# A change to a kernel

A Trainium2 kernel in raw Bass. Each change is traced through the code before it is run; then its result is given, and at the end why.

## The inputs

From the reference program:

~~~python
kernel_name = 'mk_gnn_resnorm_d4_gnn_r64_9af2a5'
~~~

The reference program's inputs, by name, type and shape:

~~~text
x: float32 [10000, 512]
src: int32 [2500]
dst: int32 [2500]
edge_attr_20: float32 [2500, 20]
edge_attr_4: float32 [2500, 4]
edge_attr_64: float32 [2500, 64]
edge_weight: float32 [2500]
L0_gnn_W1: float32 [1088, 512]
L0_gnn_b1: float32 [512]
L0_gnn_W2: float32 [512, 512]
L0_gnn_b2: float32 [512]
L0_gnn_W3: float32 [1024, 512]
L0_gnn_b3: float32 [512]
L0_gnn_W4: float32 [512, 512]
L0_gnn_b4: float32 [512]
L0_gnn_gamma: float32 [512]
L0_gnn_beta: float32 [512]
L1_gnn_W_l: float32 [512, 512]
L1_gnn_b_l: float32 [512]
L1_gnn_W_r: float32 [512, 512]
L1_gnn_gamma: float32 [512]
L1_gnn_beta: float32 [512]
L2_gnn_w_in2f_s: float32 [128, 32]
L2_gnn_w_in2f_v: float32 [128, 32]
L2_gnn_W1: float32 [20, 32]
L2_gnn_b1: float32 [32]
L2_gnn_W2: float32 [32, 192]
L2_gnn_b2: float32 [192]
L2_gnn_w_f2o1_s: float32 [64, 128]
L2_gnn_w_f2o1_v: float32 [64, 128]
L2_gnn_w_f2o2_s: float32 [128, 128]
L2_gnn_w_f2o2_v: float32 [128, 128]
L3_gnn_W: float32 [512, 1536]
~~~

## The kernel

This version passes the check below. Parts that the changes do not touch are left out, as marked.

~~~python
from contextlib import ExitStack, contextmanager
import numpy as np
import concourse.bass as bass
from concourse import mybir
F32 = mybir.dt.float32
I32 = mybir.dt.int32
ALU = mybir.AluOpType
ACT = mybir.ActivationFunctionType
AX_X = mybir.AxisListType.X
P = 128
N = 10000
D = 512
KB = D // P
E = 2500
EDGE_TILES = -(-E // P)
LAST_START = E - P
# ... lines 17 to 22 stand in the diff
EDGE64, EDGE20 = 64, 20
F = 32
B = 128
HEADS = 8
HD = D // HEADS
ATT = D + HEADS
LN_EPS = 1e-5
PLAIN_BUFS = 0
PAIRS = NODE_TILES // 2
STATE = ATT + HEADS
LOG2 = 0.6931471805599453
BIG = 3.0e38
ACT_SET = "natural_log_exp_and_others"
# ... lines 36 to 38 left out
def at_rows(index_column):
    return bass.IndirectOffsetOnAxis(ap=index_column, axis=0)
def message_phase(nc, k):
    with phase(nc, "m_") as (sb, ps, sem), ExitStack() as ctx:
# ... lines 43 to 48 left out
        x_in = sb("x_in", [P, 2, 2, D])
        xT = sb("xT", [P, 2, 2, KB, D])
# ... lines 51 to 54 left out
        msg = sb("msg", [P, 2, D])
        tile_sum = sb("tile_sum", [P, 2, D])
        p_T = [ps(f"p_T{i}", [P, D]) for i in range(2)]
        p_H = [ps(f"p_H{i}", [P, D]) for i in range(3)]
        p_F = ps("p_F", [P, D])
        p_C = ps("p_C", [P, D])
        p_S = ps("p_S", [P, D])
        PARTS, FILLS = 4, 10
        COUNTS = (3, 3, 2, 2, 3, 3, 0, 0)
        row_i = sb("row_i", [P, E], I32)
        col_f = sb("col_f", [P, 2, EDGE_TILES])
# ... lines 66 to 69 left out
        earlier = sb("earlier", [P, P])
        dummy_i, dummy_f = sb("dummy_i", [P, 1], I32), sb("dummy_f", [P, 1])
# ... lines 72 to 78 left out
        rows_in, cols_in, b3_in, filt_in, sum0_set = (
            sem("rows_in"), sem("cols_in"), sem("b3_in"), sem("filt_in"), sem("sum0_set"))
# ... lines 81 to 83 left out
        w_in, w2_in, w3_in, small_in = sem("w1_in"), sem("w2_in"), sem("w3_in"), sem("small_in")
        gathered = [sem(f"gathered{i}") for i in range(2)]
        turned, turned_out = sem("turned"), sem("turned_out")
        pre, h_done, low_done, exp_done, den_done, hid_done = (
            sem("pre"), sem("h"), sem("low"), sem("exp"), sem("den"), sem("hid"))
        c_done, c_out, s_done, s_out, scattered = (
# ... lines 90 to 177 left out
            def turn(t):
                pe.wait_ge(gathered[t % 2], 32 * (t // 2 + 1))
                for s in range(2):
                    if 2 * t + s >= 2:
                        pe.wait_ge(turned_out, 2 * t + s - 1)
                    for c in range(KB):
                        last = pe.transpose(p_T[s][:, c * P:(c + 1) * P], x_in[:, t % 2, s, c * P:(c + 1) * P],
                                            k.ident[:, :])
                    last.then_inc(turned, 1)
            def tile_sums(n):
                pe.wait_ge(c_out, n + 1)
                if n >= 1:
                    pe.wait_ge(s_out, n)
                pe.matmul(p_S[:, :], k.same_dst[:, n, :], msg[:, n % 2, :], start=True, stop=True
                          ).then_inc(s_done, 1)
# ... lines 193 to 271 left out
            def sum_out(n):
                act.wait_ge(s_done, n + 1)
                if n == 0:
                    act.wait_ge(sum0_set, 16 * FILLS)
                if n >= 2:
                    act.wait_ge(scattered, 16 * (n - 1))
                nc.scalar.activation(tile_sum[:, n % 2, :], p_S[:, :], ACT.Copy).then_inc(s_out, 1)
# ... lines 279 to 329 left out
        def _(dve):
# ... lines 331 to 342 left out
            def step(ins):
                n[0] += 1
                ins.then_inc(v, 1)
                dve.wait_ge(v, n[0])
# ... lines 347 to 411 left out
            for layer, g, q in slots:
                if g < GROUPS:
# ... lines 414 to 417 left out
                    nc.vector.tensor_scalar(h[:, c % 2, :], p_H[c % 3][:, :], -2.0 if layer else 1.0,
                                            bias[:, layer, q:q + 1], ALU.mult, ALU.add).then_inc(h_done, 1)
# ... lines 420 to 428 left out
                    for _ in range(COUNTS[c % STEPS]):
                        count(counts)
# ... lines 431 to 439 left out
            for part in range(1, PARTS):
                step(nc.vector.tensor_tensor(degree[:, 0, :], degree[:, 0, :], degree[:, part, :], ALU.add))
            step(nc.vector.reciprocal(k.inv_degree[:, :], degree[:, 0, :]))
            step(nc.vector.tensor_copy(k.share[:, :], k.inv_degree[:, :]))
            step(nc.vector.memset(k.share[0:OVERLAP, EDGE_TILES - 1:EDGE_TILES], 0.0))
# ... lines 445 to 449 left out
        def sem(name):
            sems.append(nc.alloc_semaphore(prefix + name))
            return sems[-1]
# ... lines 453 to 456 left out
def row_scale(pool, k, var, mean, tmp, rstd, shift, done, base, norms=1):
    factor, add = (1.0, LN_EPS) if norms == 1 else (1.0 + LN_EPS + LN_EPS ** 2, LN_EPS ** 3)
    nc = k.nc
    pool.sem_inc(k.passed_pool, 1)
    nc.gpsimd.tensor_scalar(tmp, var, factor, add, ALU.mult, ALU.add).then_inc(done, 1)
    pool.wait_ge(done, base + 1)
    nc.gpsimd.tensor_tensor(rstd, tmp, k.minus_half[:, 0:1], ALU.pow).then_inc(done, 1)
    pool.wait_ge(done, base + 2)
# ... lines 465 to 470 stand in the diff
        xT, x, z, h, low, den, u, uT = (two("xT", (P, KB, P)), two("x"), two("z"), two("h"),
                                        two("low"), two("den"), two("u"), two("uT", (P, KB, P)))
        xb, y, yn, yg, xbeta, zz, x1, x1T, p_row, p_sq = (
            two("xb"), two("y"), two("yn"), two("yg"), two("xbeta"), two("zz"), two("x1"),
            two("x1T", (P, KB, P)), two("p"), two("psq"))
# ... lines 476 to 478 left out
        empty = sb("empty", [P, STATE])
        p_h, p_o, p_p = ([ps(f"p_{n}{i}", [P, D]) for i in range(2)] for n in "hop")
        p_uT, p_xT = ps("p_uT", [P, D]), ps("p_xT", [P, D])
        xT_in, x_in, z_in, x1_out, p_out = ([sem(f"{n}{i}") for i in range(2)]
                                            for n in ("xT_in", "x_in", "z_in", "x1_out", "p_out"))
        h_pre, h_done, low_done, exp_done, den_done, u_done, u_turned, uT_done = (
            sem(n) for n in ("h_pre", "h_done", "low", "exp", "den", "u", "u_turned", "uT"))
        o_done, xb_done, y_done, st_done, mv_done, sc_done, yn_done, xbeta_done, yg_done, zz_done = (
            sem(n) for n in ("o", "xb", "y", "st", "mv", "sc", "yn", "xbeta", "yg", "zz"))
        st2_done, mv2_done, sc2_done, x1_done, x1_turned, x1T_done, p_done, row_done, sq_done, acc_done = (
# ... lines 489 to 506 stand in the diff
        def rows(table, i):
            return table[bass.ds(i * P, P), :]
        block = ctx.enter_context(nc.Block())
        @block.sync
        def _(sp):
            def load(i, b):
                if not isinstance(i, int) or i >= 2:
                    sp.wait_ge(h_pre, i - 1)
                sp.dma_start(xT[b][:, :, :], k.xT[bass.ds(i * P, P), :].rearrange("p (c n) -> p c n", c=KB)
                             ).then_inc(xT_in[b], 16)
                if not isinstance(i, int) or i >= 2:
                    sp.wait_ge(h_done, i - 1)
                sp.dma_start(z[b][:, :], rows(k.sum0, i)).then_inc(z_in[b], 16)
            def load_x(i, b):
                if not isinstance(i, int) or i >= 2:
                    sp.wait_ge(xbeta_done, i - 1)
                    sp.wait_ge(xb_done, i - 1)
                sp.dma_start(x[b][:, :], rows(k.x, i)).then_inc(x_in[b], 16)
            sp.wait_ge(filled, 2)
            def store_x1(i, b):
                sp.wait_ge(x1_done, i + 1)
                sp.dma_start(rows(k.x1, i), x1[b][:, :]).then_inc(x1_out[b], 16)
            def store_p(i, b):
                sp.wait_ge(row_done, i + 1)
                sp.dma_start(rows(k.p, i), p_row[b][:, :]).then_inc(p_out[b], 16)
            def fill(i, b):
# ... lines 533 to 542 stand in the diff
            def product(out, lhsT, w, done):
                for c in range(KB):
                    last = nc.tensor.matmul(out[:, :], lhsT[:, c, :], w[:, c, :], start=(c == 0), stop=(c == KB - 1))
                last.then_inc(done, 1)
            def transposes(out, row, done):
                for c in range(KB):
                    last = nc.tensor.transpose(out[:, c * P:(c + 1) * P], row[:, c * P:(c + 1) * P], k.ident[:, :])
                last.then_inc(done, 1)
            def first(i):
                return isinstance(i, int) and i < 2
            def turn_x1(i, b):
                pe.wait_ge(x1_done, i + 1)
                if not isinstance(i, int) or i >= 1:
                    pe.wait_ge(x1T_done, i)
                transposes(p_xT, x1[b], x1_turned)
            def hidden(i, b):
# ... lines 559 to 561 left out
                product(p_h[b], xT[b], k.w3a, h_pre)
            def turn_u(i, b):
                pe.wait_ge(u_done, i + 1)
                if not isinstance(i, int) or i >= 1:
                    pe.wait_ge(uT_done, i)
                transposes(p_uT, u[b], u_turned)
            def root(i, b):
                pe.wait_ge(x1T_done, i + 1)
                if isinstance(i, int) and i == 0:
# ... lines 571 to 575 left out
            def output(i, b):
                pe.wait_ge(uT_done, i + 1)
                if isinstance(i, int) and i == 0:
# ... lines 579 to 584 left out
        def _(act):
            first = lambda i: isinstance(i, int) and i < 2
# ... lines 587 to 597 left out
            def normalise_y(i, b):
# ... lines 599 to 601 left out
                nc.scalar.activation(yn[b][:, :], y[b][:, :], ACT.Identity, bias=small[b][:, 0, 2:3],
                                     scale=small[b][:, 0, 1:2]).then_inc(yn_done, 1)
            def u_turned_out(i, b):
# ... lines 605 to 607 left out
                nc.scalar.activation(uT[b][:, :, :], p_uT[:, :].rearrange("p (c n) -> p c n", c=KB), ACT.Copy,
                                     scale=-2.0).then_inc(uT_done, 1)
# ... lines 610 to 620 left out
            def normalise_x1(i, b):
# ... lines 622 to 625 left out
                nc.scalar.activation(x1[b][:, :], zz[b][:, :], ACT.Identity, bias=small[b][:, 1, 2:3],
                                     scale=small[b][:, 1, 1:2]).then_inc(x1_done, 1)
# ... lines 628 to 637 left out
        def _(dve):
# ... lines 639 to 674 left out
            def second_norm(i, b):
# ... lines 676 to 685 left out
                dve.sem_inc(k.passed_dve, 1)
                nc.vector.bn_aggr(mv[b][:, 1, :], stats[b][:, 1, :]).then_inc(mv2_done, 1)
            def finish_u(i, b):
# ... lines 689 to 691 left out
                nc.vector.scalar_tensor_tensor(out=u[b][:, :], in0=den[b][:, :], scalar=0.5, in1=h[b][:, :],
                                               op0=ALU.subtract, op1=ALU.mult).then_inc(u_done, 1)
# ... lines 694 to 697 left out
        def _(pool):
            first = lambda i: isinstance(i, int) and i < 2
            nc.gpsimd.memset(empty[:, 0:ATT], 0.0).then_inc(filled, 1)
            nc.gpsimd.memset(empty[:, ATT:STATE], -BIG).then_inc(filled, 1)
            pool.wait_ge(rows_in, 48)
            def add_beta(i, b):
                pool.wait_ge(x_in[b], landed(i, b))
                if not first(i):
                    pool.wait_ge(zz_done, i - 1)
                nc.gpsimd.tensor_tensor(xbeta[b][:, :], x[b][:, :], beta_row[:, :], ALU.add).then_inc(xbeta_done, 1)
# ... lines 708 to 713 left out
            def add_b4(i, b):
                pool.wait_ge(x_in[b], landed(i, b))
                if not first(i):
                    pool.wait_ge(y_done, i - 1)
                nc.gpsimd.tensor_tensor(xb[b][:, :], x[b][:, :], b4_row[:, :], ALU.add).then_inc(xb_done, 1)
# ... lines 719 to 724 left out
                pool.wait_ge(mv2_done, i + 1)
                if not first(i):
                    pool.wait_ge(x1_done, i - 1)
                row_scale(pool, k, mv[b][:, 1, 1:2], mv[b][:, 1, 0:1], small[b][:, 1, 0:1], small[b][:, 1, 1:2],
                          small[b][:, 1, 2:3], sc2_done, 3 * i)
# ... lines 730 to 846 stand in the diff
                nc.vector.scalar_tensor_tensor(out=k.column_acc[:, part, :], in0=rows, scalar=factor,
# ... lines 848 to 892 stand in the diff
    sem = lambda name: k.tail.enter_context(nc.semaphore("pair_" + name))
    two = lambda name, shape: [sb(f"{name}{i}", shape) for i in range(2)]
    k.pair_p, k.pair_x1, k.pair_rows = (two(n, [P, 2, D]) for n in ("p", "x1", "rows"))
    k.pair_stats, k.pair_mv = two("stats", [P, 2, 6]), two("mv", [P, 2, 2])
    k.pair_neg, k.pair_rstd, k.pair_shift = (two(n, [P, 2]) for n in ("neg", "rstd", "shift"))
# ... lines 898 to 901 left out
    k.pair_scaled, k.pair_shifted, k.pair_leaky, k.pair_y, k.pair_st, k.pair_moments, k.pair_ready, k.pair_sc, k.pair_out = (
        sem(n) for n in ("scaled", "shifted", "leaky", "y", "st", "moments", "ready", "sc", "out"))
def norm_factors(norms):
    return (1.0, LN_EPS) if norms == 1 else (1.0 + LN_EPS + LN_EPS ** 2, LN_EPS ** 3)
# ... lines 906 to 908 left out
def reciprocal_deviation(nc, k, act, var, neg_mean, rstd, shift, done, base, norms=1):
    n = var.shape[-1]
    col = 0 if norms == 1 else 1
    nc.scalar.activation(rstd, var, ACT.Ln, bias=k.eps[:, col:col + 1], scale=norm_factors(norms)[0]).then_inc(done, 1)
    act.wait_ge(done, base + 1)
    nc.scalar.activation(rstd, rstd, ACT.Exp, scale=-0.5).then_inc(done, 1)
    act.wait_ge(done, base + 2)
    for i in range(n):
        nc.scalar.activation(shift[:, i:i + 1], neg_mean[:, i:i + 1], ACT.Copy, scale=rstd[:, i:i + 1]).then_inc(done, 1)
    act.wait_ge(done, base + 2 + n)
# ... lines 919 to 922 left out
def pair_load(nc, k, sp, j):
    b, rows = j % 2, slice(j * 2 * P, (j + 1) * 2 * P)
    if j >= 2:
        sp.wait_ge(k.pair_y, j - 1)
    sp.dma_start(k.pair_p[b][:, :, :], k.p[rows, :].rearrange("(p a) d -> p a d", a=2)).then_inc(k.pair_p_in[b], 16)
    sp.dma_start(k.pair_x1[b][:, :, :], k.x1[rows, :].rearrange("(p a) d -> p a d", a=2)).then_inc(k.pair_x1_in[b], 16)
def pair_store(nc, k, sp, j):
    b, rows = j % 2, slice(j * 2 * P, (j + 1) * 2 * P)
    sp.wait_ge(k.pair_out, 2 * (j + 1))
    sp.dma_start(k.out[rows, :].rearrange("(p a) d -> p a d", a=2), k.pair_rows[b][:, :, :]).then_inc(k.pair_gone[b], 16)
def pair_leaky(nc, k, dve, j):
    b = j % 2
    a = k.pair_p[b][:, :, :]
    wide = lambda row: row[:, :].rearrange("p (a d) -> p a d", a=1).to_broadcast([P, 2, D])
# ... lines 937 to 959 left out
def pair_normalise(nc, k, act, j):
# ... lines 961 to 964 left out
    for s in range(2):
        row = k.pair_rows[b][:, s, :]
        nc.scalar.activation(row, row, ACT.Identity, bias=k.pair_shift[b][:, s:s + 1],
                             scale=k.pair_rstd[b][:, s:s + 1]).then_inc(k.pair_out, 1)
def edge_rows_phase(nc, k):
    tail_buffers(nc, k)
    with phase(nc, "e_") as (sb, ps, sem), ExitStack() as ctx:
        T = EDGE_TILES
# ... lines 973 to 978 left out
        edge, part, tile_sum = ([sb(f"{n}{i}", [P, w]) for i in range(2)]
                                for n, w in (("edge", 8 * F), ("part", 3 * F), ("tile_sum", 8 * F)))
        p_T, p_F, p_S = ([ps(f"p_{n}{i}", [P, D]) for i in range(2)] for n in "TFS")
        w_in = sem("w_in")
        other_in = [sem(f"other_in{i}") for i in range(4)]
        dst_scaled, src_scaled, shifted, leaky, y_done, st, mv_done, ready, sc, x2_done = (
            sem(n) for n in ("dst_scaled", "src_scaled", "shifted", "leaky", "y", "st", "mv", "ready", "sc", "x2"))
        turned, turned_out, feat, s_part, v_part, dot, edge_done, s_done, s_out, scattered = (
            sem(n) for n in ("turned", "turned_out", "feat", "s_part", "v_part", "dot", "edge", "s_done", "s_out", "scat"))
# ... lines 988 to 1097 left out
            def sum_out(t):
                act.wait_ge(s_done, t + 1)
                if t >= 2:
                    act.wait_ge(scattered, 16 * (t - 1))
                nc.scalar.activation(tile_sum[t % 2][:, :], p_S[t % 2][:, 0:8 * F], ACT.Copy).then_inc(s_out, 1)
# ... lines 1103 to 1112 left out
            def turn(t):
                pe.wait_ge(x2_done, 2 * t + 1)
                if t >= 2:
                    pe.wait_ge(turned_out, t - 1)
                x2 = k.dst_rows_sb[:, t, :]
                vector = x2[:, B:].rearrange("p (b c) -> p c b", c=3)
                for c in range(4):
                    last = nc.tensor.transpose(p_T[t % 2][:, c * P:(c + 1) * P],
                                               x2[:, 0:B] if c == 0 else vector[:, c - 1, :], k.ident[:, :])
                last.then_inc(turned, 1)
# ... lines 1123 to 1130 left out
            def tile_sums(t):
                pe.wait_ge(s_part, t + 1)
                pe.wait_ge(v_part, t + 1)
                pe.wait_ge(edge_done, t + 1)
                if t >= 2:
                    pe.wait_ge(s_out, t - 1)
                nc.tensor.matmul(p_S[t % 2][:, 0:8 * F], k.same_src[:, t, :], edge[t % 2][:, :], start=True, stop=True
                                 ).then_inc(s_done, 1)
# ... lines 1139 to 1149 left out
def values_phase(nc, k):
    with phase(nc, "f_") as (sb, ps, sem), ExitStack() as ctx:
        T, AHEAD, STEPS = EDGE_TILES, 6, EDGE_TILES + 4
        w1s, w1v, w2s, w2v = sb("w1s", [2 * F, B]), sb("w1v", [2 * F, B]), sb("w2s", [B, B]), sb("w2v", [B, B])
        sums = [sb(f"sums{i}", [P, 8 * F]) for i in range(AHEAD)]
        sumT = [sb(f"sumT{i}", [2 * F, 4, P]) for i in range(2)]
# ... lines 1156 to 1166 left out
        away, scoresT = sb("away", [P, P]), sb("scoresT", [HEADS, P])
        less, both = sb("less", [P, HEADS]), sb("both", [P, HEADS, HD + 1])
        old = [sb(f"old{i}", [P, STATE + HEADS]) for i in range(2)]
        new, part = sb("new", [P, STATE]), sb("part", [P, HEADS, HD + 1])
        fall, factor = sb("fall", [P, 2, HEADS]), sb("factor", [P, 2, HEADS])
        p_T = [ps(f"p_T{i}", [P, D]) for i in range(2)]
        p_O, p_R, p_qv, p_k = (ps("p_" + n, [P, D]) for n in ("O", "R", "qv", "k"))
        p_S = ps("p_S", [P, 2, D])
        w_in, w2_scaled = sem("w_in"), sem("w2_scaled")
        sums_in = [sem(f"sums_in{i}") for i in range(AHEAD)]
        turned, turned_out, first_done, first_out, logs_done, pos_done, ssp_done, second_done, y_done = (
            sem(n) for n in ("turned", "turned_out", "first", "first_out", "logs", "pos", "ssp", "second", "y"))
        st, mv_done, ready, sc, x3_done = (sem(n) for n in ("st", "mv", "ready", "sc", "x3"))
# ... lines 1180 to 1183 left out
        weighed, v_done, vw_done, s_done, old_in, new_top, fall_done, factors, scaled, part_done, merged, gone = (
            sem(n) for n in ("weighed", "v_done", "vw", "s_done", "old_in", "new_top", "fall", "factors", "scaled",
                             "part", "merged", "gone"))
# ... lines 1187 to 1256 left out
        def _(pe):
            def turn_sums(t, s):
# ... lines 1259 to 1262 left out
                for c in range(4):
                    last = nc.tensor.transpose(p_T[n % 2][0:2 * F, c * P:(c + 1) * P],
                                               sums[u % AHEAD][:, c * 2 * F:(c + 1) * 2 * F], k.ident[:, :])
                last.then_inc(turned, 1)
            def turn_x3(t, s):
# ... lines 1268 to 1271 left out
                for c in range(KB):
                    last = nc.tensor.transpose(p_T[n % 2][:, c * P:(c + 1) * P],
# ... lines 1274 to 1283 left out
            def second(t, s):
# ... lines 1285 to 1292 left out
                for c in range(4):
                    last = nc.tensor.matmul(p_R[:, 0:B] if c == 0 else vector[:, c - 1, :],
# ... lines 1295 to 1297 left out
            def product(out, xT, w, done):
                for c in range(KB):
                    last = nc.tensor.matmul(out[:, :], xT[:, c, :], w[:, c, :], start=(c == 0), stop=(c == KB - 1))
                last.then_inc(done, 1)
            def queries(t):
                pe.wait_ge(turned_out, turn_number(t + 2, 0) + 1)
# ... lines 1304 to 1307 left out
            def keys(t):
                pe.wait_ge(turned_out, turn_number(t + 2, 1) + 1)
# ... lines 1310 to 1312 left out
            def turn_scores(t):
                pe.wait_ge(aw_done, t + 1)
                nc.tensor.transpose(p_k[0:HEADS, 0:P], k.scores[:, t, :], k.ident[:, :]).then_inc(aw_turned, 1)
            def spread_scores(t):
# ... lines 1317 to 1321 left out
                for h in range(HEADS):
                    last = nc.tensor.matmul(p_S[:, h // 4, (h % 4) * P:(h % 4 + 1) * P], head_rows[0:HEADS, h, :],
                                            scoresT[:, :], start=True, stop=True)
                last.then_inc(spread_done, 1)
# ... lines 1326 to 1330 left out
            def tile_sums(t):
                pe.wait_ge(vw_done, t + 1)
                pe.wait_ge(weighed, t + 1)
                pe.wait_ge(cand_done, t + 1)
                for half in range(2):
                    hs = slice(half * HEADS // 2, (half + 1) * HEADS // 2)
                    last = nc.tensor.matmul(p_S[:, half, 0:ATT // 2].rearrange("p (h f) -> p h f", h=HEADS // 2),
                                            k.same_src[:, t, :], both[:, hs, :], start=True, stop=True)
                last.then_inc(s_done, 1)
            pe.wait_ge(w_in, 64)
            for step in range(STEPS):
                a, b, c, d = step, step - 1, step - 2, step - 3
                if 0 <= b < T:
                    second(b, 0)
# ... lines 1345 to 1356 stand in the diff
                    queries(c)
                if 0 <= d < T:
                    spread_scores(d)
                if a < T:
                    first(a, 0)
# ... lines 1362 to 1368 left out
                if 0 <= d < T:
                    tile_sums(d)
        @block.scalar
        def _(act):
            def sums_turned_out(t, s):
                u, n = 2 * t + s, turn_number(t, 2 + s)
                act.wait_ge(turned, n + 1)
                if u >= 2:
                    act.wait_ge(first_done, u - 1)
                nc.scalar.activation(sumT[s][:, :, :], p_T[n % 2][0:2 * F, :].rearrange("k (c n) -> k c n", c=4),
                                     ACT.Copy).then_inc(turned_out, 1)
            def x3_turned_out(t, s):
                n = turn_number(t + 2, s)
                act.wait_ge(turned, n + 1)
# ... lines 1383 to 1387 left out
                nc.scalar.activation(out, p_T[n % 2][:, :].rearrange("p (c n) -> p c n", c=KB), ACT.Copy
                                     ).then_inc(turned_out, 1)
            def first_product_out(t, s):
# ... lines 1391 to 1393 left out
                nc.scalar.activation(outT[t % 2][:, s, :], p_O[:, :], ACT.Copy, scale=(2 * F) ** -0.5
# ... lines 1395 to 1404 left out
            def second_product_out(t, s):
# ... lines 1406 to 1408 left out
                nc.scalar.activation(y[t % 2][:, s, :], p_R[:, :], ACT.Copy).then_inc(y_done, 1)
            def x3_rows(t):
                b = t % 2
                act.wait_ge(ready, t + 1)
                reciprocal_deviation(nc, k, act, mv[b][:, :, 1], neg[b], rstd[b][:, :], shift[b], sc, 4 * t)
                for s in range(2):
                    nc.scalar.activation(rows_of(t, s), y[b][:, s, :], ACT.Identity, bias=shift[b][:, s:s + 1],
                                         scale=rstd[b][:, s:s + 1]).then_inc(x3_done, 1)
            def query_out(t):
# ... lines 1418 to 1420 left out
                nc.scalar.activation(q[:, :], p_qv[:, :], ACT.Copy, scale=float(HD) ** -0.5).then_inc(q_out, 1)
            def scores_out(t):
                act.wait_ge(aw_turned, t + 1)
                if t:
                    act.wait_ge(spread_done, t)
                nc.scalar.activation(scoresT[:, :], p_k[0:HEADS, 0:P], ACT.Copy).then_inc(aw_out, 1)
            def away_from(t):
# ... lines 1428 to 1430 left out
                nc.scalar.activation(away[:, :], same, ACT.Copy, bias=-BIG, scale=BIG).then_inc(away_done, 1)
            def weights(t):
                act.wait_ge(less_done, t + 1)
                if t:
                    act.wait_ge(s_done, t)
                nc.scalar.activation(both[:, :, HD], less[:, :], ACT.Exp).then_inc(weighed, 1)
            def state_factors(t):
# ... lines 1438 to 1440 left out
                nc.scalar.activation(factor[:, :, :], fall[:, :, :], ACT.Exp).then_inc(factors, 1)
            nc.scalar.preload_act_table_set(ACT_SET)
            pair = 0
            for step in range(STEPS + 1):
# ... lines 1445 to 1447 left out
                    away_from(d)
                if 0 <= b < T:
                    second_product_out(b, 0)
                if 0 <= c < T:
                    x3_turned_out(c, 0)
# ... lines 1453 to 1464 stand in the diff
                if 0 <= c < T:
                    query_out(c)
                if a < T:
                    first_product_out(a, 0)
                    sums_turned_out(a, 1)
# ... lines 1470 to 1480 left out
        def _(dve):
            def softplus(t):
# ... lines 1483 to 1488 left out
                nc.vector.scalar_tensor_tensor(out=half, in0=logs[:, :, :], scalar=-LOG2, in1=pos[:, :, :],
                                               op0=ALU.add, op1=ALU.add).then_inc(ssp_done, 1)
            def moments(t, s):
# ... lines 1492 to 1498 left out
                if s:
                    dve.wait_ge(mv_done, 2 * t + 2)
                    nc.vector.tensor_scalar(neg[b][:, :], mv[b][:, :, 0], -1.0, None, ALU.mult).then_inc(ready, 1)
# ... lines 1502 to 1535 left out
            def new_maximum(t):
                buf, top = old[t % 2], new[:, ATT:STATE]
# ... lines 1538 to 1547 left out
            def merge(t):
                wide = lambda i: factor[:, i, :].rearrange("p (h a) -> p h a", a=1).to_broadcast([P, HEADS, HD + 1])
# ... lines 1550 to 1594 left out
        T = EDGE_TILES
# ... lines 1596 to 1602 left out
        inv_done, att, y_done, st, mv_done, ready, sc, out_done, gone = (
            sem(n) for n in ("inv", "att", "y", "st", "mv", "ready", "sc", "out", "gone"))
# ... lines 1605 to 1676 left out
def build(nc, args, out, debug=None):
# ... lines 1678 to 1680 left out
    k.xT = args["xT"]
    k.src_cols = args["src_cols"]
    k.dst_cols = args["dst_cols"]
    k.src_rows = args["src_rows"]
    k.dst_rows = args["dst_rows"]
# ... lines 1686 to 1716 left out
    k.sum0, k.x1, k.p, k.sum2, k.sum3, k.max3 = (
        kinds.get(name) if name in kinds else nc.dram_tensor(name, [ROWS, width], F32).ap() for name, width in TABLES)
    with ExitStack() as ctx:
        ctx.enter_context(nc.allow_non_contiguous_dma(reason="bias columns and strided weights"))
        sb = lambda name, shape, dt=F32: ctx.enter_context(nc.sbuf_tensor(name, shape, dt))
        sem = lambda name: ctx.enter_context(nc.semaphore(name))
        k.ident, k.ones, k.minus_half = sb("ident", [P, P]), sb("ones", [P, P]), sb("minus_half", [P, 4])
        k.index, k.unique = sb("index", [P, 2, EDGE_TILES], I32), sb("unique", [P, 2, EDGE_TILES], I32)
        k.inv_degree, k.share, k.minus_share = (
            sb(n, [P, EDGE_TILES]) for n in ("inv_degree", "share", "minus_share"))
        k.same_src, k.same_dst = sb("same_src", [P, EDGE_TILES, P]), sb("same_dst", [P, EDGE_TILES, P])
# ... lines 1728 to 1736 left out
        k.bn_scale, k.bn_shift = sb("bn_scale", [P, D]), sb("bn_shift", [P, D])
        k.src_rows_sb, k.dst_rows_sb = sb("src_rows_sb", [P, EDGE_TILES, D]), sb("dst_rows_sb", [P, EDGE_TILES, D])
# ... lines 1739 to 1787 left out
~~~

## The check

Each version is built for the chip and then run in the instruction-level simulator with its race detector on. The run must end, and the outputs must be finite and agree with the reference within bounds. A version can fail by a data race, a semaphore race, a deadlock, NaN or inf, wrong values, a read of memory that it has not written, or a refusal by the build. The simulator fills memory that was never written with NaN and refuses most reads of bytes that still belong to an earlier tile.

## Change 1, to the kernel above

~~~diff
--- before.py
+++ after.py
@@ -17,6 +17,7 @@
 OVERLAP = (EDGE_TILES - 1) * P - LAST_START
 ROWS = 10240
 NODE_TILES = ROWS // P
+USED_TILES = -(-N // P)
 LAST_VALID_TILE = N // P
 GROUP = 4
 GROUPS = EDGE_TILES // GROUP
@@ -465,6 +466,7 @@
     pool.sem_inc(k.passed_pool, 1)
     nc.gpsimd.tensor_scalar(shift, mean, rstd, -1.0, ALU.mult, ALU.mult).then_inc(done, 1)
 def dense_phase(nc, k):
+    k.p = nc.dram_tensor("p_rows", [ROWS + 16, D], F32).ap()
     k.state = nc.dram_tensor("state", [ROWS, STATE], F32).ap()
     with phase(nc, "d_") as (sb, ps, sem), ExitStack() as ctx:
         two = lambda name, shape=(P, D): [sb(f"{name}{i}", list(shape)) for i in range(2)]
@@ -489,18 +491,18 @@
             sem(n) for n in ("st2", "mv2", "sc2", "x1", "x1_turned", "x1T", "pp", "row", "sq", "acc"))
         wr_in, w4_in, rows_in, filled, tables_set = (
             sem("wr_in"), sem("w4_in"), sem("rows_in"), sem("filled"), sem("tables_set"))
-        DEPTH, PEELED = 5, 8
+        DEPTH, PEELED = 5, 7
         def run(eng, stages):
             def turn(i, par):
                 for lag, f in stages:
-                    if not isinstance(i, int) or 0 <= i - lag < NODE_TILES:
+                    if not isinstance(i, int) or 0 <= i - lag < USED_TILES:
                         f(i - lag, (par - lag) % 2)
             for i in range(PEELED):
                 turn(i, i % 2)
-            with eng.Fori(PEELED, NODE_TILES - 2, 2) as i:
-                turn(i, 0)
-                turn(i + 1, 1)
-            for i in range(NODE_TILES - 2, NODE_TILES + DEPTH):
+            with eng.Fori(PEELED, USED_TILES - 2, 2) as i:
+                turn(i, 1)
+                turn(i + 1, 0)
+            for i in range(USED_TILES - 2, USED_TILES + DEPTH):
                 turn(i, i % 2)
         def landed(i, par):
             return 16 * (i // 2 + 1) if isinstance(i, int) else (i + (2 - par)) * 8
@@ -533,10 +535,13 @@
                 sp.dma_start(rows(k.sum2, i), empty[:, 0:8 * F]).then_inc(tables_set, 16)
                 sp.dma_start(rows(k.state, i), empty[:, :]).then_inc(tables_set, 16)
             run(sp, [(0, load), (1, load_x), (3, store_x1), (5, store_p), (2, fill)])
-            sp.wait_ge(tables_set, 16 * 2 * NODE_TILES)
+            for table, width in ((k.sum2, 8 * F), (k.state, STATE), (k.x1, D), (k.p, D)):
+                sp.dma_start(rows(table, USED_TILES), empty[:, 0:width]).then_inc(tables_set, 16)
+            sp.dma_start(k.p[ROWS:ROWS + 16, :], empty[0:16, 0:D]).then_inc(tables_set, 16)
+            sp.wait_ge(tables_set, 16 * (2 * USED_TILES + 5))
             for b in range(2):
-                sp.wait_ge(x1_out[b], 16 * (NODE_TILES // 2))
-                sp.wait_ge(p_out[b], 16 * (NODE_TILES // 2))
+                sp.wait_ge(x1_out[b], 16 * ((USED_TILES + 1 - b) // 2))
+                sp.wait_ge(p_out[b], 16 * ((USED_TILES + 1 - b) // 2))
         @block.tensor
         def _(pe):
             pe.wait_ge(k.w3a_in, 16)
@@ -730,117 +735,143 @@
             run(pool, [(2, scale_y), (2, add_beta), (2, times_gamma), (1, add_b4), (2, scale_x1)])
 def aggregate_phase(nc, k):
     with phase(nc, "a_") as (sb, ps, sem), ExitStack() as ctx:
+        T, LINKS = EDGE_TILES, EDGE_TILES // 2
         wl = sb("wl", [P, KB, D])
-        old = sb("old", [P, EDGE_TILES, D])
-        xT = [sb(f"xT{i}", [P, KB, P]) for i in range(2)]
-        msg, square = ([sb(f"{n}{i}", [P, D]) for i in range(2)] for n in ("msg", "square"))
+        old = sb("old", [P, T, D])
+        sumT = [sb(f"sumT{i}", [P, KB, P]) for i in range(2)]
+        square = [sb(f"square{i}", [P, D]) for i in range(2)]
         tile_sum = k.dst_rows_sb
-        gamma, beta, bl, mean, var, tmp = (sb(n, [P, D]) for n in ("gamma", "beta", "bl", "mean", "var", "tmp"))
-        compact, power, diag = sb("compact", [P, KB]), sb("power", [P, KB]), msg[0]
-        p_T, p_A, p_S = ([ps(f"p_{n}{i}", [P, D]) for i in range(2)] for n in "TAS")
+        gamma, beta, bl, mean, var, tmp = (old[:, i, :] for i in range(6))
+        rows_i = sb("rows_i", [P, E], I32)
+        cross = sb("cross", [P, LINKS, P])
+        SCRATCH = 5
+        equal = k.dst_rows_sb[:, T - SCRATCH:T, :].rearrange("p t d -> p (t d)")
+        col_f, one_f, out_f, seen, twin = (
+            sb("col_f", [P, 2, T]), sb("one_f", [P, 2, T]), sb("out_f", [P, T]), sb("seen", [P, T]), sb("twin", [P, LINKS]))
+        other_row = sb("other_row", [P, 1])
+        dummy_i = sb("dummy_i", [P, 1], I32)
+        link = sb("link", [P, T], I32)
+        p_T, p_A = ([ps(f"p_{n}{i}", [P, D]) for i in range(2)] for n in "TA")
         p_sum, p_sq = ps("p_sum", [P, D]), ps("p_sq", [P, D])
         x_in, new_in = [sem(f"x_in{i}") for i in range(4)], [sem(f"new_in{i}") for i in range(4)]
-        old_in, w_in, turned, turned_out, a_done, a_out, s_done, s_out, scattered = (
-            sem(n) for n in ("old_in", "w_in", "turned", "turned_out", "done", "out", "s_done", "s_out", "scattered"))
-        old_sq, new_sq, corrected, summed, fin, power_done, diag_done, power_spread = (
-            sem(n) for n in ("old_sq", "new_sq", "corrected", "summed", "fin", "power", "diag", "power_spread"))
+        dst_in, src_in, dst_used, dummy_set, cols, cross_done, linked, firsts = (
+            sem(n) for n in ("dst_in", "src_in", "dst_used", "dummy_set", "cols", "cross", "linked", "firsts"))
+        old_in, w_in, rows_in, turned, turned_out, a_done, s_out, scattered = (
+            sem(n) for n in ("old_in", "w_in", "rows_in", "turned", "turned_out", "done", "s_out", "scattered"))
+        old_sq, new_sq, corrected, summed, fin, mean_sq, dev_done = (
+            sem(n) for n in ("old_sq", "new_sq", "corrected", "summed", "fin", "mean_sq", "dev"))
         block = ctx.enter_context(nc.Block())
         @block.sync
         def _(sp):
+            sp.dma_start(rows_i[:, :], k.dst_rows.to_broadcast([P, E])).then_inc(dst_in, 16)
             sp.dma_start(wl[:, :, :], k.L1_Wl.rearrange("(c p) n -> p c n", p=P)).then_inc(w_in, 16)
+            sp.wait_ge(dst_used, 1)
+            sp.dma_start(rows_i[:, :], k.src_rows.to_broadcast([P, E])).then_inc(src_in, 16)
+            sp.wait_ge(corrected, 2 * T)
             for out, r in ((gamma, k.L1_gamma), (beta, k.L1_beta), (bl, k.L1_bl)):
-                sp.dma_start(out[:, :], r.rearrange("(a n) -> a n", a=1).to_broadcast([P, D])).then_inc(w_in, 16)
+                sp.dma_start(out, r.rearrange("(a n) -> a n", a=1).to_broadcast([P, D])).then_inc(rows_in, 16)
         @block.gpsimd
         def _(pool):
-            for t in range(EDGE_TILES):
+            def gather_x1(t):
                 if t >= 4:
                     pool.wait_ge(x_in[t % 4], 16 * (t // 4))
                 pool.indirect_dma_start(k.src_rows_sb[:, t, :], None, k.x1[:, :], at_rows(k.index[:, 0, t:t + 1])
                                         ).then_inc(x_in[t % 4], 16)
+            def gather_old(t):
                 pool.indirect_dma_start(old[:, t, :], None, k.p[:, :], at_rows(k.index[:, 1, t:t + 1])
                                         ).then_inc(old_in, 16)
-            pool.wait_ge(old_in, 16 * EDGE_TILES)
-            for t in range(EDGE_TILES):
-                pool.wait_ge(s_out, t + 1)
-                if t:
-                    pool.wait_ge(scattered, 16 * t)
-                pool.indirect_dma_start(k.p[:, :], at_rows(k.unique[:, 1, t:t + 1]), tile_sum[:, t, :], None,
-                                        compute_op=ALU.add).then_inc(scattered, 16)
-            pool.wait_ge(scattered, 16 * EDGE_TILES)
-            for t in range(EDGE_TILES):
+            pool.iota(dummy_i[:, :], [[0, 1]], base=N + P, channel_multiplier=1).then_inc(dummy_set, 1)
+            for t in range(3):
+                gather_x1(t)
+            asked = 3
+            for t in range(T):
+                gather_old(t)
+                if t % 3 == 2:
+                    gather_x1(asked)
+                    asked += 1
+            pool.wait_ge(old_in, 16 * T)
+            pool.wait_ge(linked, 1)
+            for g in range(LINKS):
+                for t in range(asked, min(asked + 2, T)):
+                    gather_x1(t)
+                asked = min(asked + 2, T)
+                pool.wait_ge(s_out, 2 * g + 2)
+                if g:
+                    pool.wait_ge(scattered, 32 * g)
+                for t in (2 * g, 2 * g + 1):
+                    pool.indirect_dma_start(k.p[:, :], at_rows(link[:, t:t + 1]), tile_sum[:, t, :], None,
+                                            compute_op=ALU.add).then_inc(scattered, 16)
+            pool.wait_ge(scattered, 16 * T)
+            for t in range(T):
                 if t >= 4:
                     pool.wait_ge(new_in[t % 4], 16 * (t // 4))
                 pool.indirect_dma_start(k.dst_rows_sb[:, t, :], None, k.p[:, :], at_rows(k.index[:, 1, t:t + 1])
                                         ).then_inc(new_in[t % 4], 16)
-            pool.wait_ge(fin, 6)
-            nc.gpsimd.tensor_tensor(power[:, :], compact[:, :], k.minus_half[:, :], ALU.pow).then_inc(power_done, 1)
         @block.tensor
         def _(pe):
-            def turn(t):
+            def turned_sums(t):
+                even = t % 2 == 0
                 pe.wait_ge(x_in[t % 4], 16 * (t // 4 + 1))
+                if even:
+                    pe.wait_ge(x_in[(t + 1) % 4], 16 * ((t + 1) // 4 + 1))
+                    pe.wait_ge(cross_done, t // 2 + 1)
                 if t >= 2:
                     pe.wait_ge(turned_out, t - 1)
                 for c in range(KB):
-                    last = nc.tensor.transpose(p_T[t % 2][:, c * P:(c + 1) * P],
-                                               k.src_rows_sb[:, t, c * P:(c + 1) * P], k.ident[:, :])
+                    cols = slice(c * P, (c + 1) * P)
+                    last = nc.tensor.matmul(p_T[t % 2][:, cols], k.src_rows_sb[:, t, cols], k.same_dst[:, t, :],
+                                            start=True, stop=not even)
+                    if even:
+                        last = nc.tensor.matmul(p_T[t % 2][:, cols], k.src_rows_sb[:, t + 1, cols],
+                                                cross[:, t // 2, :], start=False, stop=True)
                 last.then_inc(turned, 1)
-            def tile_sums(t):
-                pe.wait_ge(a_out, t + 1)
+            turned_sums(0)
+            pe.wait_ge(w_in, 16)
+            for t in range(T):
+                if t + 1 < T:
+                    turned_sums(t + 1)
+                pe.wait_ge(turned_out, t + 1)
                 if t >= 2:
                     pe.wait_ge(s_out, t - 1)
-                nc.tensor.matmul(p_S[t % 2][:, :], k.same_dst[:, t, :], msg[t % 2][:, :], start=True, stop=True
-                                 ).then_inc(s_done, 1)
-            turn(0)
-            pe.wait_ge(w_in, 64)
-            for t in range(EDGE_TILES):
-                if t + 1 < EDGE_TILES:
-                    turn(t + 1)
-                pe.wait_ge(turned_out, t + 1)
-                if t >= 2:
-                    pe.wait_ge(a_out, t - 1)
                 for c in range(KB):
-                    last = nc.tensor.matmul(p_A[t % 2][:, :], xT[t % 2][:, c, :], wl[:, c, :],
+                    last = nc.tensor.matmul(p_A[t % 2][:, :], sumT[t % 2][:, c, :], wl[:, c, :],
                                             start=(c == 0), stop=(c == KB - 1))
                 last.then_inc(a_done, 1)
-                if t:
-                    tile_sums(t - 1)
-            tile_sums(EDGE_TILES - 1)
-            pe.wait_ge(corrected, 4 * EDGE_TILES)
+            pe.wait_ge(corrected, 4 * T)
             nc.tensor.matmul(p_sum[:, :], k.ones[:, :], k.column_acc[:, 0, :], start=True, stop=True)
             nc.tensor.matmul(p_sq[:, :], k.ones[:, :], k.column_acc[:, 1, :], start=True, stop=True
                              ).then_inc(summed, 1)
-            pe.wait_ge(diag_done, 1)
-            nc.tensor.matmul(p_T[0][:, :], k.ones[:, :], diag[:, :], start=True, stop=True).then_inc(power_spread, 1)
         @block.scalar
         def _(act):
             def turn_out(t):
                 act.wait_ge(turned, t + 1)
                 if t >= 2:
                     act.wait_ge(a_done, t - 1)
-                nc.scalar.activation(xT[t % 2][:, :, :], p_T[t % 2][:, :].rearrange("p (c n) -> p c n", c=KB),
+                nc.scalar.activation(sumT[t % 2][:, :, :], p_T[t % 2][:, :].rearrange("p (c n) -> p c n", c=KB),
                                      ACT.Copy).then_inc(turned_out, 1)
-            def sum_out(t):
-                act.wait_ge(s_done, t + 1)
-                nc.scalar.activation(tile_sum[:, t, :], p_S[t % 2][:, :], ACT.Copy).then_inc(s_out, 1)
+            nc.scalar.preload_act_table_set(ACT_SET)
             turn_out(0)
-            for t in range(EDGE_TILES):
-                if t + 1 < EDGE_TILES:
+            for t in range(T):
+                if t + 1 < T:
                     turn_out(t + 1)
                 act.wait_ge(a_done, t + 1)
-                if t >= 2:
-                    act.wait_ge(s_done, t - 1)
-                nc.scalar.activation(msg[t % 2][:, :], p_A[t % 2][:, :], ACT.Copy, scale=k.inv_degree[:, t:t + 1]
-                                     ).then_inc(a_out, 1)
-                if t:
-                    sum_out(t - 1)
-            sum_out(EDGE_TILES - 1)
-            for t in range(EDGE_TILES):
+                if t == T - SCRATCH:
+                    act.wait_ge(firsts, 1)
+                nc.scalar.activation(tile_sum[:, t, :], p_A[t % 2][:, :], ACT.Copy, scale=k.inv_degree[:, t:t + 1]
+                                     ).then_inc(s_out, 1)
+            for t in range(T):
                 act.wait_ge(new_in[t % 4], 16 * (t // 4 + 1))
-                act.wait_ge(corrected, 2 * EDGE_TILES + 2 * max(t - 1, 0))
+                act.wait_ge(corrected, 2 * T + 2 * max(t - 1, 0))
                 nc.scalar.activation(square[t % 2][:, :], k.dst_rows_sb[:, t, :], ACT.Square).then_inc(new_sq, 1)
+            act.wait_ge(summed, 1)
+            nc.scalar.activation(tmp, p_sum[:, :], ACT.Square, scale=1.0 / N).then_inc(mean_sq, 1)
+            act.wait_ge(fin, 3)
+            nc.scalar.activation(var, var, ACT.Ln).then_inc(dev_done, 1)
+            act.wait_ge(dev_done, 1)
+            nc.scalar.activation(var, var, ACT.Exp, scale=-0.5).then_inc(dev_done, 1)
         @block.vector
         def _(dve):
-            count = [0]
+            count, setup = [0], [0]
             def correct(part, rows, factor):
                 if count[0] >= 2:
                     dve.wait_ge(corrected, count[0] - 1)
@@ -848,45 +879,73 @@
                                                in1=k.column_acc[:, part, :], op0=ALU.mult, op1=ALU.add
                                                ).then_inc(corrected, 1)
                 count[0] += 1
-            dve.wait_ge(old_in, 16 * EDGE_TILES)
-            for t in range(EDGE_TILES):
+            def ready(ins):
+                setup[0] += 1
+                ins.then_inc(cols, 1)
+                dve.wait_ge(cols, setup[0])
+            ready(nc.vector.tensor_copy(col_f[:, :, :], k.index[:, :, :]))
+            ready(nc.vector.tensor_copy(one_f[:, :, :], k.unique[:, :, :]))
+            dve.wait_ge(dummy_set, 1)
+            ready(nc.vector.tensor_copy(other_row[:, :], dummy_i[:, :]))
+            dve.wait_ge(dst_in, 16)
+            for g in range(LINKS):
+                mask = nc.vector.tensor_scalar(cross[:, g, :], rows_i[:, 2 * g * P:(2 * g + 1) * P],
+                                               col_f[:, 1, 2 * g + 1:2 * g + 2], None, ALU.is_equal)
+                if g < LINKS - 1:
+                    mask.then_inc(cross_done, 1)
+            ready(mask)
+            dve.sem_inc(dst_used, 1)
+            ready(nc.vector.tensor_reduce(twin[:, :], cross[:, :, :], AX_X, ALU.max))
+            nc.vector.memset(cross[0:OVERLAP, LINKS - 1, :], 0.0).then_inc(cross_done, 1)
+            odd = lambda buf: buf.rearrange("p (g a) -> p g a", a=2)[:, :, 1:2]
+            away = one_f[:, 1, :]
+            wide = lambda col: col.rearrange("p (g a) -> p g a", a=1)
+            ready(nc.vector.tensor_scalar(odd(out_f[:, :]), odd(away), float(N), None, ALU.is_ge))
+            ready(nc.vector.tensor_tensor(wide(twin[:, :]), wide(twin[:, :]), odd(out_f[:, :]), ALU.max))
+            ready(nc.vector.tensor_scalar(odd(out_f[:, :]), odd(col_f[:, 1, :]), other_row[:, 0:1], -1.0, ALU.subtract,
+                                          ALU.mult))
+            ready(nc.vector.tensor_tensor(odd(out_f[:, :]), odd(out_f[:, :]), wide(twin[:, :]), ALU.mult))
+            ready(nc.vector.tensor_tensor(odd(away), odd(out_f[:, :]), odd(col_f[:, 1, :]), ALU.add))
+            nc.vector.tensor_copy(link[:, :], away).then_inc(linked, 1)
+            dve.wait_ge(src_in, 16)
+            ready(nc.vector.memset(seen[:, 0:1], 0.0))
+            for t in range(1, T):
+                ready(nc.vector.tensor_scalar(equal[:, 0:t * P], rows_i[:, 0:t * P], col_f[:, 0, t:t + 1], None,
+                                              ALU.is_equal, ALU.add, accum_out=seen[:, t:t + 1]))
+            ready(nc.vector.tensor_scalar(seen[:, :], seen[:, :], float(ROWS), None, ALU.mult))
+            ready(nc.vector.tensor_tensor(out_f[:, :], seen[:, :], one_f[:, 0, :], ALU.add))
+            nc.vector.tensor_copy(k.unique[:, 1, :], out_f[:, :]).then_inc(firsts, 1)
+            dve.wait_ge(old_in, 16 * T)
+            for t in range(T):
                 if t >= 2:
                     dve.wait_ge(corrected, 2 * t - 2)
                 nc.vector.tensor_tensor(square[t % 2][:, :], old[:, t, :], old[:, t, :], ALU.mult).then_inc(old_sq, 1)
                 correct(0, old[:, t, :], k.minus_share[:, t:t + 1])
                 dve.wait_ge(old_sq, t + 1)
                 correct(1, square[t % 2][:, :], k.minus_share[:, t:t + 1])
-            for t in range(EDGE_TILES):
+            for t in range(T):
                 dve.wait_ge(new_in[t % 4], 16 * (t // 4 + 1))
                 correct(0, k.dst_rows_sb[:, t, :], k.share[:, t:t + 1])
                 dve.wait_ge(new_sq, t + 1)
                 correct(1, square[t % 2][:, :], k.share[:, t:t + 1])
             dve.wait_ge(summed, 1)
-            dve.wait_ge(w_in, 64)
+            dve.wait_ge(rows_in, 48)
             n = [0]
             def step(ins):
                 n[0] += 1
                 ins.then_inc(fin, 1)
                 dve.wait_ge(fin, n[0])
-            step(nc.vector.tensor_scalar(mean[:, :], p_sum[:, :], 1.0 / N, None, ALU.mult))
-            step(nc.vector.tensor_tensor(tmp[:, :], mean[:, :], mean[:, :], ALU.mult))
-            step(nc.vector.scalar_tensor_tensor(out=var[:, :], in0=p_sq[:, :], scalar=1.0 / N, in1=tmp[:, :],
+            step(nc.vector.tensor_scalar(mean, p_sum[:, :], 1.0 / N, None, ALU.mult))
+            dve.wait_ge(mean_sq, 1)
+            step(nc.vector.scalar_tensor_tensor(out=var, in0=p_sq[:, :], scalar=1.0 / N, in1=tmp,
                                                 op0=ALU.mult, op1=ALU.subtract))
-            step(nc.vector.tensor_scalar(var[:, :], var[:, :], 0.0, LN_EPS, ALU.max, ALU.add))
-            ident = k.ident[:, :].rearrange("p (a f) -> p a f", a=1).to_broadcast([P, KB, P])
-            tmp3 = tmp[:, :].rearrange("p (c f) -> p c f", c=KB)
-            step(nc.vector.tensor_tensor(tmp3, var[:, :].rearrange("p (c f) -> p c f", c=KB), ident, ALU.mult))
-            step(nc.vector.tensor_reduce(compact[:, :], tmp3, AX_X, ALU.add))
-            dve.wait_ge(power_done, 1)
-            nc.vector.tensor_tensor(diag[:, :].rearrange("p (c f) -> p c f", c=KB), ident,
-                                    power[:, :].rearrange("p (c a) -> p c a", a=1).to_broadcast([P, KB, P]),
-                                    ALU.mult).then_inc(diag_done, 1)
-            dve.wait_ge(power_spread, 1)
-            step(nc.vector.tensor_tensor(k.bn_scale[:, :], p_T[0][:, :], gamma[:, :], ALU.mult))
-            step(nc.vector.tensor_tensor(mean[:, :], mean[:, :], bl[:, :], ALU.add))
-            step(nc.vector.tensor_tensor(mean[:, :], bl[:, :], mean[:, :], ALU.subtract))
-            step(nc.vector.tensor_tensor(mean[:, :], mean[:, :], k.bn_scale[:, :], ALU.mult))
-            step(nc.vector.tensor_tensor(k.bn_shift[:, :], mean[:, :], beta[:, :], ALU.add))
+            step(nc.vector.tensor_scalar(var, var, 0.0, LN_EPS, ALU.max, ALU.add))
+            step(nc.vector.tensor_tensor(mean, mean, bl, ALU.add))
+            step(nc.vector.tensor_tensor(mean, bl, mean, ALU.subtract))
+            dve.wait_ge(dev_done, 2)
+            step(nc.vector.tensor_tensor(k.bn_scale[:, :], var, gamma, ALU.mult))
+            step(nc.vector.tensor_tensor(mean, mean, k.bn_scale[:, :], ALU.mult))
+            step(nc.vector.tensor_tensor(k.bn_shift[:, :], mean, beta, ALU.add))
 def tail_buffers(nc, k):
     k.tail = ExitStack()
     sb = lambda name, shape: k.tail.enter_context(nc.sbuf_tensor("pair_" + name, shape, F32, side="right"))
@@ -1345,12 +1404,12 @@
                 if 0 <= c < T:
                     turn_x3(c, 0)
                     turn_x3(c, 1)
-                if 0 <= d < T:
-                    turn_scores(d)
                 if 0 <= b < T:
                     second(b, 1)
                 if a < T:
                     turn_sums(a, 0)
+                if 0 <= d < T:
+                    turn_scores(d)
                 if 0 <= c < T:
                     if c == 0:
                         pe.wait_ge(k.wqk_in, 32)
@@ -1453,12 +1512,12 @@
                     x3_turned_out(c, 1)
                 if 0 <= e < T:
                     state_factors(e)
-                if 0 <= d < T:
-                    scores_out(d)
                 if 0 <= b < T:
                     second_product_out(b, 1)
                 if a < T:
                     sums_turned_out(a, 0)
+                if 0 <= d < T:
+                    scores_out(d)
                 for _ in range(max(late - 1, min(late, 1))):
                     pair_normalise(nc, k, act, pair)
                     pair += 1
~~~

### Trace

1. The diff in order.
 - `USED_TILES` = 79. `k.p` becomes `p_rows`, [10256, 512].
 - `run`: `PEELED` 7, 79 tiles, loop parities swapped.
 - Tail of `sp`: five fills from `empty`, new counts on `tables_set`, `x1_out`, `p_out`.
 - `aggregate_phase`: sums before the product; new `cross`, `link`, `rows_i`, `seen`, `twin`; paired scatters; row constants in `old`; Ln/Exp instead of pow; `k.unique[:, 1, :]` overwritten.
 - `values_phase`: `turn_scores` and `scores_out` move later in the step.

2. Loop cover. The peeled turns are 0 to 6. `Fori(7, 77, 2)` takes 7, 9, ..., 75 and so covers 7 to 76, and the tail covers 77 to 83. Index 7 is odd and gets par 1. `landed` at i = 7 gives (7+1)*8 = 64, and the integer form gives 16*(3+1) = 64. With lag 5 the first dynamic index is 2, so the dynamic branches that assume i >= 2 hold. Tile 78 at lag 0 falls at i = 78, in the integer tail. The loop is consistent.

3. Fills. `empty` has 528 columns, of which 0 to 519 are zero and 520 to 527 are -BIG. The slices are 256, 528, 512 and 512 wide, at rows 10112 to 10239, plus 16 rows at 10240. `sp.wait_ge(filled, 2)` precedes them. `fill` shows two increments per tile, so the total is 2*79+5 = 163 DMAs, matching the wait. Even tiles number 40 and odd 39: `(79+1-b)//2` gives 40 and 39. Every row of p is written.

4. Does the pairing of tiles compute the right sums? `cross[p, g, j]` is 1 when odd edge p has the destination of even edge j. The PE result is `src_rows^T @ same_dst` plus, for even tiles, `src_rows(t+1)^T @ cross`. The contraction runs over edge partitions, as in the old `tile_sums`. Scaling by `inv_degree` afterwards is equal, since every summand shares the destination. Tile 19 starts at 2372 and repeats 60 edges; `memset(cross[0:OVERLAP, LINKS - 1, :], 0.0)` drops them from tile 18's sum. `twin` is reduced before that memset, so repeated edges go to a dummy row. The arithmetic holds.

5. Are the two scatters of a pair disjoint? For odd tiles `out_f` = (col - other)*-1, times `twin`, plus col, giving other_row when twin is 1. `other_row` is 10128 + p, ending at 10255, inside 10256 rows. Odd edges whose destination occurs in the even tile, or whose unique value is >= N, leave for that range. The even dummies come from a left-out line; `is_ge` against N shows they start at N or above, and a base of N with 128 partitions would end at 10127. On that reading no row is shared, and the next pair waits `scattered, 32 * g`.

6. Gathers and progress. `asked` starts at 3, reaches 9 through t = 2, 5, ..., 17, then 11 after g = 0, 13 after g = 1, and 20 by g = 5. The wait `s_out, 2g+2` needs `turned_sums(2g+2)`, hence x1 tiles to 2g+3; 11+2g are already requested. At g = 9 everything is requested. `cross_done` receives nine increments from masks and one from the memset, and t = 18 waits for 10. No cycle forms.

7. Scratch `equal` occupies `dst_rows_sb` tiles 15 to 19: 2560 columns against 19*128 = 2432 used. ACT waits `firsts` at t = 15 before writing there. `firsts` depends on `src_in`, `linked` work and DVE only, not on ACT. `rows_i` is reloaded only after `dst_used`, which follows the wait on the last mask; the Trainium skill calls VectorE's queue strict FIFO, though left to itself a same-engine read still wants a semaphore, and `ready` supplies one.

8. PSUM groups. Each column chunk issues start=True and then, for even t, start=False immediately. A later chunk's start clears only status bits in that bank, not data, and the earlier chunk is already finished. `p_T` reuse waits `turned_out, t - 1`; `p_A` reuse waits `s_out, t - 1`. Both close.

9. Row constants in `old`. The loads wait `corrected, 2 * T` = 40, which is after both corrections of every old tile. `mean`, `var` and `tmp` are written after `summed`, itself after 80 corrections. DVE waits `rows_in, 48` for the three loads. Closed.

10. Closing statistics. ACT does Square of `p_sum` with scale 1/N; DVE waits `mean_sq` before using `tmp`. `fin` is 3 after the clamp, then Ln and Exp, and `dev_done` 2 gates `bn_scale`. The mean is turned into bl - (mean + bl). No operand is read early.
 Do ACT and DVE touch `p_sum` together? Both wait only `summed, 1`, and DVE's mean step also reads `p_sum`. Nothing orders the two reads. The Trainium skill says ScalarE and VectorE reads of one bank and quadrant collide on the chip. Both are reads, so no value is changed; whether the check's detector counts read against read is not shown. This stays open as the main risk.

11. `k.unique[:, 1, :]` changes meaning from destination to source rows. The printed scatter now uses `link`; later printed lines do not read it. Any reader lies in left-out lines, which cannot settle it.

12. `values_phase`. `turn_scores(d)` still precedes `spread_scores(d)`, and `scores_out(d)` still follows. The moved-ahead `second(b, 1)` and `turn_sums(a, 0)` meet ACT's matching `second_product_out` and `sums_turned_out` in the same order. No new mutual wait appears.

13. Space: removed are `msg` (4 KiB) and six rows (12 KiB); added are `rows_i` (about 10 KiB), `cross` (5 KiB) and small columns. The total does not grow materially.

14. Weighing. Counts, rows and waits close. The riskiest new access is the pair of unordered scatters, closed by `other_row` and `twin`. The shared `p_sum` read is a hazard on the chip that may or may not be flagged. The forecast leans to a pass, with a bank conflict as the leading alternative.

Verdict before the run: it passes the check (chance of passing: 60 in 100).

### Result

The version failed with a data race.

~~~text
PsumBankConflict: PSUM bank conflict (core 0): DVE READ(a_p_sum) and the earlier Activation READ(a_p_sum) both use PSUM bank 4, partitions 0-31, and nothing orders them: the earlier instruction is Activation instruction #1127 and engine DVE is only synchronized with Activation instructions through #1126.
Prior Instruction I-5252 : ACT Activation wait:S[a_summed]>=1 out=[dt.float32@a_old_set+2560:[[10240, 128], [1, 512]]] in=[dt.float32@a_p_sum_set:[[512, 128], [1, 512]], 0, 0.0001, 0] func=ActivationFunctionType.Square  update:S[a_mean_sq]++1
Current Instruction I-5598 : DVE TensorScalarPtr wait:S[a_rows_in]>=48 out=[dt.float32@a_old_set+1536:[[10240, 128], [1, 512]]] in=[dt.float32@a_p_sum_set:[[512, 128], [1, 512]], 0.0001] op0=AluOpType.mult reverse0=False op1=AluOpType.bypass reverse1=False apply_transpose=False is_tensor_scalar_addr=False is_scalar_tensor_tensor=False is_tensor_tensor_scan=False negate_second_output=False  update:S[a_fin]++1
~~~

## Trying a fix

Step 10 of the trace already found this fault. Activation instruction #1127, the `Square` that updates `a_mean_sq`, and the DVE multiply that updates `a_fin` both read `a_p_sum` in bank 4. The DVE is synchronized only through #1126, so its `mean_sq` wait comes one instruction too late.

~~~diff
--- before.py
+++ after.py
@@ -936,6 +936,6 @@
                 ins.then_inc(fin, 1)
                 dve.wait_ge(fin, n[0])
+            dve.wait_ge(mean_sq, 1)
             step(nc.vector.tensor_scalar(mean, p_sum[:, :], 1.0 / N, None, ALU.mult))
-            dve.wait_ge(mean_sq, 1)
             step(nc.vector.scalar_tensor_tensor(out=var, in0=p_sq[:, :], scalar=1.0 / N, in1=tmp,
                                                 op0=ALU.mult, op1=ALU.subtract))
~~~

The `Square` increments `mean_sq` on completion, so the DVE's read of `p_sum` now follows it, and the later read of `tmp` stays guarded. The `Square` needs only `summed` and ACT's earlier work, none of which needs `fin`, so no cycle forms. All counts and the space total are unchanged. The remaining risk is a later fault that this stop hid, such as an unseen reader of `k.unique[:, 1, :]` or the reordered `values_phase`. Chance of passing: 80 in 100.

The patched version passed the check.

The run confirms that the conflict on `p_sum` is gone and that all later work meets the check, but the patched version was not run on a chip. The patch cures the fault and keeps the ScalarE `Square`. It gives up only the overlap of that `Square` with the mean step. Another place to mend is `tmp`: VectorE could square `mean` itself, as it did before the change.

## Why change 1 failed

The rule is in the Trainium skill's PSUM page: accesses by two engines to one bank and quadrant must be ordered, reads against reads included. That page measures a ScalarE read with a VectorE read raising `PSUM_COLLISION`, mostly with wrong data, so a chip run would be harmed if the two overlap in time.

Before the change VectorE alone read `p_sum` and took `tmp` from `mean` in SBUF.

The trace in hindsight. Step 10 found the pair and gave the right rule, then left it open: "Both are reads, so no value is changed; whether the check's detector counts read against read is not shown." The first half contradicts the PSUM page, which says colliding readers mostly get wrong data. The text on the check names a race detector and data races, and it exempts no reads.

Step 14 then called the paired scatters the riskiest new access, kept the conflict as the leading alternative, and forecast a pass. The patched version passed with those scatters as the change left them.

Step 13 is sound: 16 KiB is removed against about 15 KiB plus small columns.

To carry over. When a change gives a second engine an access to a PSUM tile, a read included, check that semaphores order it against the other engine's reads and writes of that bank and quadrant; a shared wait on the producing matmul does not.
